# A change to a kernel

A Trainium2 kernel in Tile. Each change is traced through the code before it is run; then its result is given, and at the end why.

## The inputs

From the reference program:

~~~python
kernel_name = 'mk_prb_d1_jaxref_r4_5d60d1'
~~~

The reference program's inputs, by name, type and shape:

~~~text
L0_attn_x: float32 [2, 4096, 512]
L0_attn_W_to_kv: float32 [128, 512]
L0_attn_W_compress: float32 [64, 128]
L0_attn_ln_gamma: float32 [64]
L0_attn_ln_beta: float32 [64]
L0_attn_W_q_comp: float32 [64, 64]
L0_attn_W_kv_comp: float32 [128, 64]
L0_attn_W_comp2lat: float32 [128, 64]
L0_attn_W_out_res: float32 [512, 128]
L0_attn_b_out_res: float32 [512]
L0_ffn_router_w: float32 [16, 512]
L0_ffn_gate_w: float32 [16, 512, 256]
L0_ffn_up_w: float32 [16, 512, 256]
L0_ffn_down_w: float32 [16, 256, 512]
L0_ffn_shared_gate_w: float32 [512, 512]
L0_ffn_shared_up_w: float32 [512, 512]
L0_ffn_shared_down_w: float32 [512, 512]
~~~

## The kernel

This version passes the check below.

~~~python
from contextlib import ExitStack
import concourse.bass as bass
import concourse.tile as tile
from concourse import mybir
from concourse.masks import make_identity
from concourse._compat import with_exitstack
F32 = mybir.dt.float32
I32 = mybir.dt.int32
U32 = mybir.dt.uint32
AF = mybir.ActivationFunctionType
ALU = mybir.AluOpType
AX = mybir.AxisListType
DRAM = bass.MemoryType.DRAM
PSUM = bass.MemoryType.PSUM
SP = mybir.EngineType.SP
ORDERED = {mybir.EngineType.PE, mybir.EngineType.DVE, mybir.EngineType.Activation}
P = 128
NB, T, D = 2, 4096, 512
NTOK = NB * T
NT = NTOK // P
NG = NTOK // 512
GPB = T // 512
NPR = T // 256
NPA = 7
DC = 64
NE, FE, FS = 16, 256, 512
TOPK = 2
EPS = 1e-5
NEG = -1e30
SCALE = 1.0 / 8.0
SB = 256
NPF = -(-(NTOK * TOPK - NE * (SB - 1)) // SB)
NBLK = (NTOK * TOPK + NE * (P - 1)) // P
NSG = NBLK - 2 * NPF
NU = NPF + NSG
NSLOT = NBLK * P
WBUFS = 3
GBUFS = 6
@with_exitstack
def tile_mla_then_moe(
    ctx: ExitStack,
    tc: tile.TileContext,
    x: bass.AP,
    W_to_kv: bass.AP,
    W_compress: bass.AP,
    ln_gamma: bass.AP,
    ln_beta: bass.AP,
    W_q_comp: bass.AP,
    W_kv_comp: bass.AP,
    W_comp2lat: bass.AP,
    W_out_res: bass.AP,
    b_out_res: bass.AP,
    router_w: bass.AP,
    gate_w: bass.AP,
    up_w: bass.AP,
    down_w: bass.AP,
    shared_gate_w: bass.AP,
    shared_up_w: bass.AP,
    shared_down_w: bass.AP,
    rope: bass.AP,
    out: bass.AP,
):
    nc = tc.nc
    mm, tr = nc.tensor.matmul, nc.tensor.transpose
    V, S, G = nc.vector, nc.scalar, nc.gpsimd
    dram = ctx.enter_context(tc.tile_pool(name="dram", bufs=1, space=DRAM))
    xn_d = dram.tile([NTOK, D + TOPK], F32, name="xn_d")
    acc_d = dram.tile([NTOK, D], F32, name="acc_d")
    y_d = dram.tile([NSLOT, D], F32, name="y_d")
    ps = ctx.enter_context(tc.tile_pool(name="ps", bufs=2, space=PSUM))
    def psA(name):
        return ps.tile([P, 2, 512], F32, tag="A", name=name)
    def psB(name):
        return ps.tile([P, 512], F32, tag="B", name=name)
    def psO(name, second=False):
        return ps.tile([P, 512], F32, tag="T" if second else "O", name=name, bufs=1)
    keep = ctx.enter_context(tc.tile_pool(name="keep", bufs=1))
    def kept(shape, dtype, name):
        return keep.tile(shape, dtype, tag=name, name=name)
    ident = kept([P, P], F32, "ident")
    make_identity(nc, ident)
    eps_t = kept([P, 1], F32, "eps_t")
    G.memset(eps_t, EPS)
    mask = kept([P, 512], F32, "mask")
    G.memset(mask, 0.0)
    G.affine_select(out=mask[:, 384:512], in_=mask[:, 384:512], compare_op=ALU.is_ge, fill=NEG,
                    base=0, pattern=[[-1, P]], channel_multiplier=1)
    qT = [kept([P, 512], F32, f"qT{h}") for h in range(GPB)]
    kT = [kept([P, 512], F32, f"kT{h}") for h in range(GPB)]
    vv = [kept([P, NB, 4, DC], F32, f"vv{h}") for h in range(GPB)]
    WO = kept([P, D], F32, "WO")
    rl = kept([P, NB, 2 * NPR], F32, "rl")
    pos_all = kept([P, TOPK, NT], U32, "pos_all")
    pos = [pos_all[:, k] for k in range(TOPK)]
    table = kept([P, NBLK], U32, "table")
    choice = kept([P, NBLK], F32, "choice")
    eb = kept([1, NU], I32, "eb")
    iot = kept([P, NBLK], F32, "iot")
    G.iota(iot, pattern=[[1, NBLK]], base=0, channel_multiplier=0, allow_small_or_imprecise_dtypes=True)
    at = ctx.enter_context(tc.tile_pool(name="at", bufs=2))
    tb = ctx.enter_context(tc.tile_pool(name="rt", bufs=1))
    ones = tb.tile([P, P], F32, name="ones")
    G.memset(ones, 1.0)
    tri = tb.tile([P, P], F32, name="tri")
    G.memset(tri, 1.0)
    G.affine_select(out=tri, in_=tri, compare_op=ALU.is_gt, fill=0.0, base=0,
                    pattern=[[1, P]], channel_multiplier=-1)
    oh = [tb.tile([P, NT, NE], F32, name=f"oh{k}") for k in range(TOPK)]
    ranks = tb.tile([P, TOPK, NT], F32, name="ranks")
    rank = [ranks[:, k] for k in range(TOPK)]
    run = tb.tile([P, NE], F32, name="run0")
    G.memset(run, 0.0)
    tok = tb.tile([P, TOPK, NT], F32, name="tok")
    pid = tb.tile([P, 1], F32, name="pid")
    G.iota(pid, pattern=[[1, 1]], base=0, channel_multiplier=1, allow_small_or_imprecise_dtypes=True)
    G.iota(tok, pattern=[[1, TOPK], [TOPK * P, NT]], base=0, channel_multiplier=TOPK, allow_small_or_imprecise_dtypes=True)
    ft2 = tb.tile([P, 1], F32, name="ft2")
    code = tb.tile([P, NE], F32, name="code")
    sums = [tb.tile([P, 2, NE], F32, name=f"sums{u}") for u in range(2)]
    codes = tb.tile([P, TOPK, NT], F32, name="codes")
    lo = tb.tile([P, TOPK, NT], F32, name="lo")
    hi = tb.tile([P, TOPK, NT], F32, name="hi")
    def offsets():
        cnt_i = tb.tile([P, NE], I32, name="cnt_i")
        V.tensor_copy(cnt_i, run)
        V.tensor_scalar(cnt_i, cnt_i, SB.bit_length() - 1, None, ALU.logical_shift_right)
        fr = tb.tile([P, 2, NE], F32, name="fr")
        V.tensor_copy(fr[:, 0, :], cnt_i)
        rem = tb.tile([P, NE], F32, name="rem")
        V.scalar_tensor_tensor(rem, fr[:, 0, :], -float(SB), run, ALU.mult, ALU.add)
        V.tensor_scalar(cnt_i, rem, float(P - 1), None, ALU.add)
        V.tensor_scalar(cnt_i, cnt_i, P.bit_length() - 1, None, ALU.logical_shift_right)
        V.tensor_copy(fr[:, 1, :], cnt_i)
        ca, cb = sums
        V.tensor_copy(ca, fr)
        s = 1
        while s < NE:
            V.tensor_copy(cb[:, :, 0:s], ca[:, :, 0:s])
            V.tensor_tensor(cb[:, :, s:], ca[:, :, s:], ca[:, :, 0:NE - s], ALU.add)
            ca, cb = cb, ca
            s *= 2
        V.tensor_scalar(ft2, ca[:, 0, NE - 1:NE], 2.0, None, ALU.mult)
        exc = tb.tile([P, 2, NE], F32, name="exc")
        V.tensor_tensor(exc, ca, fr, ALU.subtract)
        V.scalar_tensor_tensor(code, fr[:, 0, :], 128.0, exc[:, 0, :], ALU.mult, ALU.add)
        off = tb.tile([P, NE], F32, name="off")
        V.scalar_tensor_tensor(off, fr[:, 0, :], -2.0, exc[:, 1, :], ALU.mult, ALU.add)
        V.tensor_scalar(off, off, ft2, None, ALU.add)
        V.scalar_tensor_tensor(code, code, 256.0, off, ALU.mult, ALU.add)
        sums[:] = [ca, cb]
    def offsets_of_tokens():
        for k in range(TOPK):
            (V if k == 0 else G).tensor_tensor(oh[k], oh[k], code.unsqueeze(1).to_broadcast([P, NT, NE]), ALU.mult)
        for k in range(TOPK):
            V.tensor_reduce(codes[:, k, :], oh[k], AX.X, ALU.add)
    def slots():
        ci = tb.tile([P, TOPK, NT], U32, name="ci")
        V.tensor_copy(ci, codes)
        part = tb.tile([P, TOPK, NT], U32, name="part")
        field = []
        for shift, bits in ((15, 7), (8, 7), (0, 8)):
            V.tensor_scalar(part, ci, shift, (1 << bits) - 1, ALU.logical_shift_right, ALU.bitwise_and)
            f_k = tb.tile([P, TOPK, NT], F32, name=f"field{shift}")
            V.tensor_copy(f_k, part)
            field.append(f_k)
        fF, fA, fB = field
        V.scalar_tensor_tensor(fF, fF, float(SB), ranks, ALU.mult, ALU.is_le)
        V.scalar_tensor_tensor(fB, fA, -2.0, fB, ALU.mult, ALU.add)
        V.tensor_tensor(fB, fB, fF, ALU.mult)
        V.scalar_tensor_tensor(fA, fA, float(SB), ranks, ALU.mult, ALU.add)
        V.scalar_tensor_tensor(fA, fB, float(P), fA, ALU.mult, ALU.add)
        V.tensor_copy(pos_all, fA)
        V.tensor_scalar(part, pos_all, P - 1, None, ALU.bitwise_and)
        V.tensor_copy(lo, part)
        V.tensor_scalar(part, pos_all, 7, None, ALU.logical_shift_right)
        V.tensor_copy(hi, part)
    def experts_of_units():
        fb = tb.tile([P, 1], F32, name="fb")
        V.tensor_scalar(fb, pid, float(NPF), None, ALU.add)
        V.scalar_tensor_tensor(fb, pid, 2.0, fb, ALU.mult, ALU.min)
        ends = tb.tile([P, 2 * NE], F32, name="ends")
        V.tensor_scalar(ends[:, 0:NE], sums[0][:, 0, :], 2.0, None, ALU.mult)
        V.tensor_scalar(ends[:, NE:], sums[0][:, 1, :], ft2, None, ALU.add)
        V.tensor_scalar(ends, ends, fb, None, ALU.is_le)
        eu = tb.tile([P, 1], F32, name="eu")
        V.tensor_reduce(eu, ends, AX.X, ALU.add)
        over = tb.tile([P, 1], F32, name="over")
        V.tensor_tensor(over, fb, ft2, ALU.is_ge)
        V.scalar_tensor_tensor(eu, over, -float(NE), eu, ALU.mult, ALU.add)
        V.tensor_scalar(eu, eu, float(NE - 1), None, ALU.min)
        return eu
    def experts_to_row(eu):
        pt = psB("pt_eu")
        tr(pt[0:1, 0:P], eu, ident)
        V.tensor_copy(eb, pt[0:1, 0:NU])
    with tc.tile_pool(name="p1w", bufs=1) as pw:
        gam = pw.tile([P, 1], F32, name="gam")
        bet = pw.tile([P, 1], F32, name="bet")
        RC = pw.tile([P, 4, NE + DC], F32, name="RC")
        Wqk = pw.tile([P, P], F32, name="Wqk")
        Wqk_r = pw.tile([P, P], F32, name="Wqk_r")
        WvT = pw.tile([P, DC], F32, name="WvT")
        b_bc = pw.tile([P, D], F32, name="b_bc")
        Wg = pw.tile([P, 4, FS], F32, name="Wg")
        Wu = pw.tile([P, 4, FS], F32, name="Wu")
        Wd = pw.tile([P, 4, D], F32, name="Wd")
        with tc.tile_pool(name="pro", bufs=1) as pro:
            rw = pro.tile([NE, D], F32, name="rw")
            S.dma_start(out=rw, in_=router_w)
            wtk = pro.tile([P, D], F32, name="wtk")
            S.dma_start(out=wtk, in_=W_to_kv)
            wcm = pro.tile([DC, P], F32, name="wcm")
            S.dma_start(out=wcm, in_=W_compress)
            wqk = pro.tile([P, 2, DC], F32, name="wqk")
            wv = pro.tile([DC, 2, DC], F32, name="wv")
            wcl = pro.tile([P, 2, DC], F32, name="wcl")
            for u in range(2):
                S.dma_start(out=wqk[0:DC, u, :], in_=W_q_comp)
                S.dma_start(out=wqk[DC:P, u, :], in_=W_kv_comp[0:DC, :])
                S.dma_start(out=wv[:, u, :], in_=W_kv_comp[DC:P, :])
                S.dma_start(out=wcl[:, u, :], in_=W_comp2lat)
                S.dma_start(out=gam[u * DC:(u + 1) * DC, :], in_=ln_gamma.unsqueeze(1))
                S.dma_start(out=bet[u * DC:(u + 1) * DC, :], in_=ln_beta.unsqueeze(1))
            wor = pro.tile([P, 4, P], F32, name="wor")
            S.dma_start(out=wor, in_=W_out_res.rearrange("(c p) l -> p c l", p=P))
            G.dma_start(out=Wg, in_=shared_gate_w.rearrange("(c p) f -> p c f", p=P))
            G.dma_start(out=Wu, in_=shared_up_w.rearrange("(c p) f -> p c f", p=P))
            G.dma_start(out=Wd, in_=shared_down_w.rearrange("(c p) f -> p c f", p=P))
            S.dma_start(out=b_bc, in_=b_out_res.partition_broadcast(P))
            pt = psB("pt_rw")
            for c in range(4):
                tr(pt[:, c * NE:(c + 1) * NE], rw[:, c * P:(c + 1) * P], ident[:NE, :NE])
            V.tensor_copy(RC[:, :, 0:NE], pt[:, 0:4 * NE].rearrange("p (c e) -> p c e", e=NE))
            pt = psB("pt_wcm")
            tr(pt[:, 0:DC], wcm, ident[:DC, :DC])
            wcmT = pro.tile([P, DC], F32, name="wcmT")
            V.tensor_copy(wcmT, pt[:, 0:DC])
            pt = psB("pt_wc")
            for c in range(4):
                mm(out=pt[:, c * DC:(c + 1) * DC], lhsT=wtk[:, c * P:(c + 1) * P], rhs=wcmT,
                   start=True, stop=True)
            V.tensor_copy(RC[:, :, NE:], pt[:, 0:4 * DC].rearrange("p (c e) -> p c e", e=DC))
            pt = psB("pt_qk")
            tr(pt[:, 0:P], wqk.rearrange("p u d -> p (u d)"), ident)
            tr(pt[:, P:P + DC], wv.rearrange("p u d -> p (u d)"), ident[:DC, :DC])
            V.tensor_copy(Wqk, pt[:, 0:P])
            V.tensor_copy(WvT, pt[:, P:P + DC])
            for h in (0, DC):
                V.tensor_scalar(Wqk_r[:, h:h + 32], Wqk[:, h + 32:h + 64], -1.0, None, ALU.mult)
                V.tensor_copy(Wqk_r[:, h + 32:h + 64], Wqk[:, h:h + 32])
            pt = psB("pt_wor")
            for c in range(4):
                tr(pt[:, c * P:(c + 1) * P], wor[:, c, :], ident)
            wsum = pro.tile([P, D], F32, name="wsum")
            V.tensor_tensor(wsum, pt, wtk, ALU.add)
            pt = psB("pt_wo")
            mm(out=pt, lhsT=wcl.rearrange("p u d -> p (u d)"), rhs=wsum, start=True, stop=True)
            V.tensor_copy(WO, pt)
        with tc.tile_pool(name="p1", bufs=2) as p1:
            def load_x(g):
                t = p1.tile([P, 4, D], F32, tag="x", name=f"x{g}")
                nc.sync.dma_start(
                    out=t, in_=x[g * 512:(g + 1) * 512, :].rearrange("(i p) d -> p i d", p=P)
                )
                return t
            def rstd_of(mv, n, name):
                r = p1.tile([P, n], F32, tag="rstd", name=name, bufs=4)
                S.activation(r, mv[:, :, 1], AF.Sqrt, bias=eps_t)
                V.reciprocal(r, r)
                return r
            def front(g, xt):
                st = p1.tile([P, 4, 6], F32, tag="st", name=f"st{g}")
                mv = p1.tile([P, 4, 2], F32, tag="mv", name=f"mv{g}")
                for i in range(4):
                    V.bn_stats(st[:, i, :], xt[:, i, :])
                    V.bn_aggr(mv[:, i, :], st[:, i, :])
                r = rstd_of(mv, 4, f"rx{g}")
                xn = p1.tile([P, 4, D + TOPK], F32, tag="xn", name=f"xn{g}")
                for i in range(4):
                    V.tensor_scalar(xn[:, i, 0:D], xt[:, i, :], mv[:, i, 0:1], r[:, i:i + 1],
                                    ALU.subtract, ALU.mult)
                G.tensor_tensor(xt, xt, b_bc.unsqueeze(1).to_broadcast([P, 4, D]), ALU.add)
                return (xn,)
            def rank_of(g, idx8):
                nonlocal run
                j = slice(g * 4, g * 4 + 4)
                idf = p1.tile([P, 4, TOPK], F32, tag="idf", name=f"idf{g}")
                V.tensor_copy(idf, idx8[:, :, 0:TOPK])
                for k in range(TOPK):
                    V.tensor_tensor(oh[k][:, j, :], iot[:, 0:NE].unsqueeze(1).to_broadcast([P, 4, NE]),
                                    idf[:, :, k:k + 1].to_broadcast([P, 4, NE]), ALU.is_equal)
                both = p1.tile([P, 4, NE], F32, tag="both", name=f"both{g}")
                G.tensor_tensor(both, oh[0][:, j, :], oh[1][:, j, :], ALU.add)
                pt = psB(f"prk{g}")
                for u, W in enumerate((tri, ones)):
                    mm(out=pt[:, u * 64:(u + 1) * 64], lhsT=W, rhs=both.rearrange("p i e -> p (i e)"),
                       start=True, stop=True)
                sl = p1.tile([P, 4, NE], F32, tag="sl", name=f"sl{g}")
                for i in range(4):
                    V.tensor_tensor(sl[:, i, :], pt[:, i * NE:(i + 1) * NE], run, ALU.add)
                    nxt = tb.tile([P, NE], F32, tag="run", name=f"run{g}_{i}", bufs=3)
                    V.tensor_tensor(nxt, pt[:, 64 + i * NE:64 + (i + 1) * NE], run, ALU.add)
                    run = nxt
                for k in range(TOPK):
                    t = p1.tile([P, 4, NE], F32, tag="rkt", name=f"rkt{g}_{k}")
                    G.tensor_tensor(t, oh[k][:, j, :], sl, ALU.mult)
                    V.tensor_reduce(rank[k][:, j], t, AX.X, ALU.add)
            def group(g, xt, xn, cn, ahead):
                xnT = p1.tile([P, 4, 512], F32, tag="xnT", name=f"xnT{g}", bufs=1)
                for c in range(4):
                    pt = psB(f"pt{g}_{c}")
                    for i in range(4):
                        tr(pt[:, i * P:(i + 1) * P], xn[:, i, c * P:(c + 1) * P], ident)
                    (S.copy if c % 2 else V.tensor_copy)(xnT[:, c, :], pt)
                plc = psO(f"plc{g}")
                lc = plc.rearrange("p (i f) -> p i f", f=P)
                for i in range(4):
                    for c in range(4):
                        mm(out=lc[:, i, 0:NE + DC], lhsT=xnT[:, c, i * P:(i + 1) * P], rhs=RC[:, c, :],
                           start=(c == 0), stop=(c == 3))
                lg = p1.tile([P, 4, NE], F32, tag="lg", name=f"lg{g}")
                V.tensor_copy(lg, lc[:, :, 0:NE])
                st = p1.tile([P, 4, 6], F32, tag="st", name=f"stc{g}")
                mv = p1.tile([P, 4, 2], F32, tag="mv", name=f"mvc{g}")
                for i in range(4):
                    V.bn_stats(st[:, i, :], lc[:, i, NE:NE + DC])
                    V.bn_aggr(mv[:, i, :], st[:, i, :])
                r = rstd_of(mv, 4, f"rc{g}")
                b = g // GPB
                for i in range(4):
                    V.tensor_scalar(cn[:, i, b, :], lc[:, i, NE:NE + DC], mv[:, i, 0:1], r[:, i:i + 1],
                                    ALU.subtract, ALU.mult)
                top8 = p1.tile([P, 4, 8], F32, tag="top8", name=f"top8{g}")
                idx8 = p1.tile([P, 4, 8], U32, tag="idx8", name=f"idx8{g}")
                for i in range(4):
                    V.max(out=top8[:, i, :], in_=lg[:, i, :])
                    V.max_index(out=idx8[:, i, :], in_max=top8[:, i, :], in_values=lg[:, i, :])
                dl = p1.tile([P, 4, 1], F32, tag="dl", name=f"dl{g}")
                V.tensor_tensor(dl, top8[:, :, 1:2], top8[:, :, 0:1], ALU.subtract)
                S.activation(dl, dl, AF.Exp)
                ww = p1.tile([P, 4, 1], F32, tag="ww", name=f"ww{g}")
                V.tensor_scalar(ww, dl, 1.0, None, ALU.add)
                V.reciprocal(ww, ww)
                V.tensor_copy(xn[:, :, D:D + 1], ww)
                V.tensor_tensor(xn[:, :, D + 1:D + 2], dl, ww, ALU.mult)
                nxt = ahead()
                nc.sync.dma_start(
                    out=xn_d[g * 512:(g + 1) * 512, :].rearrange("(i p) d -> p i d", p=P), in_=xn
                )
                hT = p1.tile([P, 4, 512], F32, tag="hT", name=f"hT{g}", bufs=1)
                for f in range(4):
                    gu = psA(f"gu{g}_{f}")
                    for u, W in enumerate((Wg, Wu)):
                        for c in range(4):
                            mm(out=gu[:, u, :], lhsT=W[:, c, f * P:(f + 1) * P], rhs=xnT[:, c, :],
                               start=(c == 0), stop=(c == 3))
                    sg = p1.tile([P, 512], F32, tag="sg", name=f"sg{g}_{f}")
                    S.activation(sg, gu[:, 0, :], AF.Silu)
                    V.tensor_tensor(hT[:, f, :], sg, gu[:, 1, :], ALU.mult)
                rank_of(g, idx8)
                ac = p1.tile([P, 4, D], F32, tag="ac", name=f"ac{g}", bufs=1)
                for i in range(4):
                    pd = psO(f"pd{g}_{i}", second=(i % 2 == 0))
                    for f in range(4):
                        mm(out=pd, lhsT=hT[:, f, i * P:(i + 1) * P], rhs=Wd[:, f, :],
                           start=(f == 0), stop=(f == 3))
                    V.tensor_tensor(ac[:, i, :], pd, xt[:, i, :], ALU.add)
                nc.sync.dma_start(
                    out=acc_d[g * 512:(g + 1) * 512, :].rearrange("(i p) d -> p i d", p=P), in_=ac
                )
                if nxt is None:
                    offsets()
                    eu.append(experts_of_units())
                    offsets_of_tokens()
                    slots()
                return nxt
            eu = []
            def project(h, cn):
                cs = p1.tile([P, 2, 512], F32, tag="cs", name=f"cs{h}")
                nc.sync.dma_start(out=cs, in_=rope[:, :, h * 512:(h + 1) * 512])
                pt = psB(f"ptc{h}")
                for i in range(4):
                    tr(pt[:, i * P:(i + 1) * P], cn[:, i].rearrange("p b d -> p (b d)"), ident)
                chT = p1.tile([P, 512], F32, tag="chT", name=f"chT{h}")
                V.tensor_scalar(chT, pt, gam, bet, ALU.mult, ALU.add)
                for w, dst in ((0, qT[h]), (DC, kT[h])):
                    qk = psA(f"qk{h}_{w}")
                    for u, W in enumerate((Wqk, Wqk_r)):
                        for b in range(NB):
                            e = slice(b * DC, (b + 1) * DC)
                            mm(out=qk[e, u, :], lhsT=W[e, w:w + DC], rhs=chT[e, :], start=True, stop=True)
                    ro = p1.tile([P, 2, 512], F32, tag="ro", name=f"ro{h}_{w}")
                    V.tensor_tensor(ro, qk, cs, ALU.mult)
                    G.tensor_tensor(dst, ro[:, 0, :], ro[:, 1, :], ALU.add)
                pv = psA(f"pv{h}")
                for i in range(4):
                    for b in range(NB):
                        e = slice(b * DC, (b + 1) * DC)
                        mm(out=pv[:, b, i * DC:(i + 1) * DC], lhsT=chT[e, i * P:(i + 1) * P],
                           rhs=WvT[e, :], start=True, stop=True)
                S.copy(vv[h].rearrange("p b i d -> p b (i d)"), pv[:, :, 0:4 * DC])
            seq = [b * GPB + h for h in range(GPB) for b in range(NB)]
            x_first = load_x(seq[0])
            cur = (x_first, *front(seq[0], x_first))
            cn = None
            for n, g in enumerate(seq):
                def ahead(n=n):
                    if n + 1 == len(seq):
                        return None
                    t = load_x(seq[n + 1])
                    return (t, *front(seq[n + 1], t))
                if g < GPB:
                    cn = p1.tile([P, 4, NB, DC], F32, tag="cn", name=f"cn{g}")
                cur = group(g, *cur, cn, ahead)
                if g >= GPB:
                    project(g - GPB, cn)
            experts_to_row(eu.pop())
    waiting = []
    def exps(n, upto=None):
        while waiting and (n > 0 or (upto is not None and any(k <= upto for k, _ in waiting))):
            waiting.pop(0)[1]()
            n -= 1
    def bank_pair(name):
        t = psA(name)
        return t[:, 0, :], t[:, 1, :]
    def score_steps(E_tile, p, banks=bank_pair):
        rows = ([], [])
        steps = []
        for i in range(2):
            qb = 2 * p + i
            n = (qb + 1) * P
            nch = (n + 511) // 512
            mx = at.tile([P, NB, 8], F32, tag="mx", name=f"mx{qb}", bufs=4)
            sm = at.tile([P, NB, 4], F32, tag="sm", name=f"sm{qb}", bufs=4)
            nb = at.tile([P, NB], F32, tag="nb", name=f"nb{qb}", bufs=4)
            def chunk(c, i=i, qb=qb, n=n, nch=nch, mx=mx, sm=sm, nb=nb):
                w = min(512, n - c * 512)
                if c % 2 == 0:
                    rows[i].append(E_tile(p, f"E{qb}_{c}"))
                E = rows[i][c // 2]
                sc = banks(f"s{qb}_{c}")
                q = qT[p // 2][:, (qb % 4) * P:(qb % 4 + 1) * P]
                for b in range(NB):
                    e = slice(b * DC, (b + 1) * DC)
                    mm(out=sc[b][:, 0:w], lhsT=q[e, :], rhs=kT[c][e, 0:w], start=True, stop=True)
                o = (c % 2) * 512
                for b in range(NB):
                    dst, m = E[:, b, o:o + w], mx[:, b, c:c + 1]
                    if c == nch - 1:
                        V.tensor_tensor_reduce(out=dst, in0=sc[b][:, 0:w], in1=mask[:, 512 - w:], scale=SCALE,
                                               scalar=NEG, op0=ALU.add, op1=ALU.max, accum_out=m)
                    else:
                        V.tensor_scalar(dst, sc[b][:, 0:w], SCALE, None, ALU.mult, ALU.max, accum_out=m)
                if c < nch - 1:
                    return
                V.tensor_reduce(nb, mx[:, :, 0:nch], AX.X, ALU.max, negate=True)
                def piece(c, b, last):
                    w = min(1024, n - c * 1024)
                    E = rows[i][c][:, b, 0:w]
                    S.activation(E, E, AF.Exp, bias=nb[:, b:b + 1], accum_out=sm[:, b, c:c + 1])
                    if last:
                        r = rl[:, :, qb]
                        V.tensor_reduce(r, sm[:, :, 0:len(rows[i])], AX.X, ALU.add)
                        V.reciprocal(r, r)
                for c in range(len(rows[i])):
                    for b in range(NB):
                        last = c == len(rows[i]) - 1 and b == NB - 1
                        waiting.append(((p, c), lambda c=c, b=b, last=last: piece(c, b, last)))
            for c in range(nch):
                steps.append(lambda c=c, chunk=chunk: chunk(c))
        return rows, steps
    def attention(E_tile, first, last, rows, extras, alternate, E_read=lambda t: None):
        late = []
        def products(p, oT, eTs, n):
            for j, (eT, q0) in eTs:
                for b in range(NB):
                    mm(out=oT[b * DC:(b + 1) * DC, q0:256], lhsT=vv[j // 4][:, b, j % 4, :],
                       rhs=eT[:, b, q0:], start=(j == 0), stop=(j == n - 1))
            if eTs[-1][0] == n - 1:
                V.tensor_copy(qT[p // 2][:, (p % 2) * 256:(p % 2 + 1) * 256], oT[:, 0:256])
        for p in range(first, last):
            nxt, steps = score_steps(E_tile, p + 1) if p + 1 < last else (None, [])
            oT = psO(f"oT{p}", alternate and p % 2 == 1)
            more = extras(p)
            n, M = 2 * p + 2, p + 1
            early = max(1, M - 2)
            for m in range(M):
                exps(0, (p, (2 * m + 1) // 8))
                eTs = []
                for u in range(2):
                    j = 2 * m + u
                    i0 = 1 if j == n - 1 else 0
                    pt = psB(f"et{p}_{j}")
                    for b in range(NB):
                        for i in range(i0, 2):
                            tr(pt[:, b * 256 + i * P:b * 256 + (i + 1) * P],
                               rows[i][j // 8][:, b, (j % 8) * P:(j % 8 + 1) * P], ident)
                    if j % 8 == 7 or j == n - 1:
                        for i in range(2):
                            E_read(rows[i][j // 8])
                    eT = at.tile([P, NB, 256], F32, tag="eT", name=f"eT{p}_{j}", bufs=5)
                    (V.tensor_copy if u == 1 and alternate and m % 3 == 0 else S.copy)(
                        eT[:, :, i0 * P:], pt.rearrange("p (b q) -> p b q", b=NB)[:, :, i0 * P:])
                    eTs.append((j, (eT, i0 * P)))
                for f in more[len(more) * m // M:len(more) * (m + 1) // M]:
                    f()
                if m < early:
                    for f in steps[len(steps) * m // early:len(steps) * (m + 1) // early]:
                        f()
                exps(2)
                if late:
                    late.pop()()
                late.append(lambda p=p, oT=oT, eTs=eTs, n=n: products(p, oT, eTs, n))
            rows = nxt
        late.pop()()
    ring_k = ctx.enter_context(tc.tile_pool(name="rk", bufs=4))
    on_way = tc.tile_pool(name="wx", bufs=1)
    wx = on_way.__enter__()
    ring_a = tc.tile_pool(name="ra", bufs=4)
    ra_ = ring_a.__enter__()
    def E_of(pool, name):
        return pool.tile([P, NB, 1024], F32, tag="E", name=name)
    def E_first(p, name):
        return E_of(ring_k if p % 2 or p == 0 else ra_, name)
    assert NPA % 2 == 1
    in_order = tc.manual_schedule(engines=ORDERED)
    in_order.__enter__()
    rows, todo = score_steps(E_first, 0)
    for f in todo:
        f()
    exps(9)
    ptab = psO("ptab", second=True)
    def fill_table(n):
        j, k = n // TOPK * 4, n % TOPK
        ol = ra_.tile([P, 4, P], F32, tag="ol", name=f"ol{n}", bufs=3)
        V.tensor_tensor(ol, iot[:, 0:P].unsqueeze(1).to_broadcast([P, 4, P]),
                        lo[:, k, j:j + 4].unsqueeze(2).to_broadcast([P, 4, P]), ALU.is_equal)
        oht = ra_.tile([P, 4, NBLK], F32, tag="oht", name=f"oht{n}", bufs=3)
        V.tensor_tensor(oht, iot.unsqueeze(1).to_broadcast([P, 4, NBLK]),
                        hi[:, k, j:j + 4].unsqueeze(2).to_broadcast([P, 4, NBLK]), ALU.is_equal)
        G.tensor_tensor(oht, oht, tok[:, k, j:j + 4].unsqueeze(2).to_broadcast([P, 4, NBLK]), ALU.mult)
        tabled.append((ol, oht))
    tabled = []
    fills = NT // 4 * TOPK
    def add_table(n):
        ol, oht = tabled[n]
        for i in range(4):
            mm(out=ptab[:, 0:NBLK], lhsT=ol[:, i, :], rhs=oht[:, i, :], start=(n == 0 and i == 0),
               stop=(n == fills - 1 and i == 3))
    units = []
    for n in range(NPF):
        units.append((n, [2 * n, 2 * n + 1]))
        if n < NSG:
            units.append((NPF + n, [2 * NPF + n]))
    flow = [(u, blk) for u, blks in units for blk in blks]
    steps2 = [flow[n:n + 2] for n in range(0, len(flow), 2)]
    weights = {}
    gathered = {}
    def fetch(u):
        e = nc.values_load(
            eb[0:1, u:u + 1], engines=[SP], min_val=0, max_val=NE - 1,
            skip_runtime_bounds_check_because="a count of at most 16 flags, held to 15 on the chip",
        )
        k = len(weights) % (WBUFS + 1)
        pool, bufs = (wx, WBUFS) if k < WBUFS else (ex, 1)
        wgu = pool.tile([P, 4, 2 * FE], F32, tag="wgu", name=f"wgu{u}", bufs=bufs)
        wdn = pool.tile([P, 2, D], F32, tag="wdn", name=f"wdn{u}", bufs=bufs)
        nc.sync.dma_start(
            out=wgu[:, :, 0:FE],
            in_=gate_w[bass.ds(e, 1), :, :].rearrange("e (c p) f -> p (e c) f", p=P))
        nc.sync.dma_start(
            out=wgu[:, :, FE:],
            in_=up_w[bass.ds(e, 1), :, :].rearrange("e (c p) f -> p (e c) f", p=P))
        nc.sync.dma_start(
            out=wdn,
            in_=down_w[bass.ds(e, 1), :, :].rearrange("e (c p) f -> p (e c) f", p=P))
        weights[u] = wgu, wdn
    def fetch_for(t, upto=NU):
        todo = steps2[t] if upto == NU else units[:upto]
        for u, _ in todo:
            if u not in weights:
                fetch(u)
    def gather_for(t):
        for _, n in steps2[t] if t < len(steps2) else []:
            x_n = wx.tile([P, D + TOPK], F32, tag="xg", name=f"xg{n}", bufs=GBUFS)
            G.indirect_dma_start(
                out=x_n, out_offset=None, in_=xn_d,
                in_offset=bass.IndirectOffsetOnAxis(ap=table[:, n:n + 1], axis=0))
            gathered[n] = x_n
    def table_done():
        both = tb.tile([P, NBLK], U32, name="both")
        V.tensor_copy(both, ptab[:, 0:NBLK])
        V.tensor_scalar(table, both, 1, None, ALU.logical_shift_right)
        V.tensor_scalar(both, both, 1, None, ALU.bitwise_and)
        V.tensor_copy(choice, both)
    filling = [lambda: fill_table(0), lambda: fill_table(1), lambda: fetch_for(0, WBUFS)]
    for n in range(fills):
        if n + 2 < fills:
            filling.append(lambda n=n: fill_table(n + 2))
        filling.append(lambda n=n: add_table(n))
    filling += [table_done, lambda: [gather_for(t) for t in range(GBUFS // 2)]]
    macros = NPA * (NPA + 1) // 2 - NPA
    def fill(p):
        k = len(filling)
        done = p * (p + 1) // 2
        return filling[k * done // macros:k * (done + p + 1) // macros]
    attention(E_first, 0, NPA, rows, fill, False)
    ring_a.__exit__(None, None, None)
    with tc.tile_pool(name="ex", bufs=2) as ex:
        fetch_for(1)
        xts = {}
        acts = {}
        slot_w = {}
        def x_T(t):
            xt = ex.tile([P, 2, 4, P], F32, tag="xt", name=f"xt{t}")
            for v, (_, n) in enumerate(steps2[t]):
                x_n = gathered.pop(n)
                pt = psB(f"pxt{n}")
                for c in range(4):
                    tr(pt[:, c * P:(c + 1) * P], x_n[:, c * P:(c + 1) * P], ident)
                V.tensor_copy(xt[:, v].rearrange("p c t -> p (c t)"), pt)
                w = ex.tile([P, 1], F32, tag="sw", name=f"sw{n}", bufs=10)
                V.tensor_tensor(w, x_n[:, D + 1:D + 2], x_n[:, D:D + 1], ALU.subtract)
                V.scalar_tensor_tensor(w, w, choice[:, n:n + 1], x_n[:, D:D + 1], ALU.mult, ALU.add)
                slot_w[n] = w
            xts[t] = xt
        def gate_up(t):
            xt = xts.pop(t)
            pg = psA(f"pg{t}")
            h = ex.tile([P, 2, FE], F32, tag="h", name=f"eh{t}")
            for v, (u, n) in enumerate(steps2[t]):
                for c in range(4):
                    mm(out=pg[:, v, :], lhsT=xt[:, v, c, :], rhs=weights[u][0][:, c, :],
                       start=(c == 0), stop=(c == 3))
            for v, (_, n) in enumerate(steps2[t]):
                sg = ex.tile([P, FE], F32, tag="sg", name=f"esg{n}")
                S.activation(sg, pg[:, v, 0:FE], AF.Silu)
                V.tensor_tensor(h[:, v, :], sg, pg[:, v, FE:], ALU.mult)
            acts[t] = h
        def h_T(t):
            h = acts[t]
            w = len(steps2[t])
            pt = psO(f"pht{t}", second=(t % 2 == 1))
            for v in range(w):
                for c in range(2):
                    k = v * 2 + c
                    tr(pt[:, k * P:(k + 1) * P], h[:, v, c * P:(c + 1) * P], ident)
            hT = ex.tile([P, 4, P], F32, tag="ehT", name=f"ehT{t}")
            V.tensor_copy(hT[:, 0:2 * w].rearrange("p c t -> p (c t)"), pt[:, 0:w * FE])
            acts[t] = hT
        def down(t):
            hT = acts.pop(t)
            py = psA(f"py{t}")
            for v, (u, n) in enumerate(steps2[t]):
                for c in range(2):
                    mm(out=py[:, v, :], lhsT=hT[:, v * 2 + c, :], rhs=weights[u][1][:, c, :],
                       start=(c == 0), stop=(c == 1))
            for v, (_, n) in enumerate(steps2[t]):
                y = ex.tile([P, D], F32, tag="y", name=f"y{n}", bufs=4)
                S.activation(y, py[:, v, :], AF.Copy, scale=slot_w.pop(n))
                S.dma_start(out=y_d[n * P:(n + 1) * P, :], in_=y)
        rows, todo = score_steps(E_first, NPA, lambda name: [psB(f"{name}_{b}") for b in range(NB)])
        half = len(todo) // 2
        t0 = len(steps2) - 6 - len(todo)
        for t in range(2):
            x_T(t)
        for t in range(len(steps2) + 1):
            if t < len(steps2):
                fetch_for(min(t + 2, len(steps2) - 1))
                if t:
                    gather_for(t - 1 + GBUFS // 2)
                gate_up(t)
            if t0 <= t < t0 + len(todo):
                todo[t - t0]()
            if t:
                down(t - 1)
            if t >= t0 + half:
                exps(1)
            if t + 2 < len(steps2):
                x_T(t + 2)
            if t < len(steps2):
                h_T(t)
    on_way.__exit__(None, None, None)
    rb_ = ctx.enter_context(tc.tile_pool(name="rb", bufs=8))
    fin = ctx.enter_context(tc.tile_pool(name="fin", bufs=2))
    live = []
    def E_rest(p, name):
        pool = rb_ if sum(t[0] is rb_ for t in live) < 8 else ring_k
        t = E_of(pool, name)
        live.append((pool, t))
        return t
    def E_read(t):
        live[:] = [e for e in live if e[1] is not t]
    parts = {}
    def load_parts(p):
        if p >= NPR:
            return
        tiles = {}
        for i in range(2):
            for b in range(NB):
                j = b * (NT // NB) + 2 * p + i
                t = fin.tile([P, D], F32, tag="ac", name=f"fac{j}", bufs=12)
                nc.sync.dma_start(out=t, in_=acc_d[j * P:(j + 1) * P, :])
                tiles[i, b] = j, t
        for k in range(TOPK):
            for j, t in tiles.values():
                G.indirect_dma_start(
                    out=t, out_offset=None, in_=y_d,
                    in_offset=bass.IndirectOffsetOnAxis(ap=pos[k][:, j:j + 1], axis=0),
                    compute_op=ALU.add)
        parts[p] = tiles
    def combine(p, i):
        if i == 0:
            load_parts(p + 2)
        qb = 2 * p + i
        po = psA(f"po{qb}")
        for b in range(NB):
            e = slice(b * DC, (b + 1) * DC)
            mm(out=po[:, b, :], lhsT=qT[p // 2][e, (qb % 4) * P:(qb % 4 + 1) * P], rhs=WO[e, :],
               start=True, stop=True)
        for b in range(NB):
            j, a = parts[p][i, b]
            V.scalar_tensor_tensor(a, po[:, b, :], rl[:, b, qb:qb + 1], a, ALU.mult, ALU.add)
            nc.sync.dma_start(out=out[j * P:(j + 1) * P, :], in_=a)
    due = {}
    for c in range(NPR - 1):
        for i in range(2):
            due[6 + 7 * c + 3 * i] = (c, i)
    ends = {p: (p + 1) * (p + 2) // 2 - NPA * (NPA + 1) // 2 for p in range(NPA, NPR)}
    assert all(7 * c + 6 >= ends.get(c, 0) for c in range(NPR - 1)) and max(due) < ends[NPR - 1]
    def sums_of(p):
        first = ends[p] - (p + 1)
        return [lambda x=x: combine(*due[x]) if x in due else None for x in range(first, ends[p])]
    live += [(ring_k, t) for r in rows for t in r]
    for p in range(2):
        load_parts(p)
    attention(E_rest, NPA, NPR, rows, sums_of, True, E_read)
    for i in range(2):
        combine(NPR - 1, i)
    in_order.__exit__(None, None, None)
_INS = [
    'L0_attn_x', 'L0_attn_W_to_kv', 'L0_attn_W_compress', 'L0_attn_ln_gamma', 'L0_attn_ln_beta',
    'L0_attn_W_q_comp', 'L0_attn_W_kv_comp', 'L0_attn_W_comp2lat', 'L0_attn_W_out_res',
    'L0_attn_b_out_res', 'L0_ffn_router_w', 'L0_ffn_gate_w', 'L0_ffn_up_w', 'L0_ffn_down_w',
    'L0_ffn_shared_gate_w', 'L0_ffn_shared_up_w', 'L0_ffn_shared_down_w',
]
def _rope():
    import numpy as np
    inv = (np.float32(1.0) / np.float32(10000.0) ** (np.arange(0, DC, 2, dtype=np.float32) / np.float32(DC))).astype(np.float32)
    f = np.arange(T, dtype=np.float32)[None, :] * inv[:, None]
    c, s = np.cos(f), np.sin(f)
    return np.ascontiguousarray(np.stack([np.tile(c, (4, 1)), np.tile(s, (4, 1))], axis=1).astype(np.float32))
def kernel(**inputs):
    import numpy as np
    import concourse.bacc as bacc
    from concourse.bass_utils import run_bass_kernel_spmd as run
    nc = bacc.Bacc("TRN2", target_bir_lowering=False, num_devices=1)
    given = {name: np.ascontiguousarray(inputs[name]) for name in _INS}
    shape = given['L0_attn_x'].shape
    given['L0_attn_x'] = given['L0_attn_x'].reshape(NTOK, D)
    given['rope'] = _rope()
    arrays, args = {}, []
    for name, a in given.items():
        arrays[f"in_{name}_dram"] = a
        args.append(nc.dram_tensor(f"in_{name}_dram", a.shape, mybir.dt.from_np(a.dtype), kind="ExternalInput").ap())
    args.append(nc.dram_tensor("out_0_dram", (NTOK, D), F32, kind="ExternalOutput").ap())
    with tile.TileContext(nc) as tc:
        tile_mla_then_moe(tc, *args)
    r = run(nc, [arrays], core_ids=[0])
    return r.results[0]["out_0_dram"].reshape(shape)
~~~

## The check

Each version is built for the chip and then run in the instruction-level simulator with its race detector on. The run must end, and the outputs must be finite and agree with the reference within bounds. A version can fail by a data race, a semaphore race, a deadlock, NaN or inf, wrong values, a read of memory that it has not written, or a refusal by the build. The simulator fills memory that was never written with NaN and refuses most reads of bytes that still belong to an earlier tile. Tile gives a tile its slot at its first write; tiles of one tag take their slots in the order in which the code first writes them, while other ready work may be reordered; a deadlock over slots is found when the kernel is built. The race detector takes semaphore waits and drains, with what follows from them, as order. Queue order serves between TensorE's matmuls and transposes, except in the row-tile case below; on another engine it does not order a compute instruction's write after an earlier compute instruction's read, whatever the distance. It also counts as data races, when nothing orders them, two engines on one PSUM bank and 32-partition quadrant, reads included; two matmuls from different row tiles of one tiling mode into one bank and quadrant; and two Pool instructions in which different Q7 cores both read or both write the same 16 partitions, the cores being counted from each operand's start partition. A wait on an engine's compute instruction covers its earlier compute instructions. Most reads of SBUF or PSUM bytes last written under another tensor's name are refused, padding included.

## Change 1, to the kernel above

~~~diff
--- before.py
+++ after.py
@@ -423,6 +423,8 @@
     def bank_pair(name):
         t = psA(name)
         return t[:, 0, :], t[:, 1, :]
+    def two_banks(name):
+        return [psB(f"{name}_{u}") for u in range(2)]
     def score_steps(E_tile, p, banks=bank_pair):
         rows = ([], [])
         steps = []
@@ -469,48 +471,66 @@
             for c in range(nch):
                 steps.append(lambda c=c, chunk=chunk: chunk(c))
         return rows, steps
-    def attention(E_tile, first, last, rows, extras, alternate, E_read=lambda t: None):
+    H = P // 2
+    def attention(E_tile, first, last, rows, extras, banks, copies, E_read=lambda t: None):
         late = []
-        def products(p, oT, eTs, n):
-            for j, (eT, q0) in eTs:
+        def turn(p, js, eT, n):
+            pt = banks(f"et{p}_{js[0]}")
+            for u, j in enumerate(js):
                 for b in range(NB):
-                    mm(out=oT[b * DC:(b + 1) * DC, q0:256], lhsT=vv[j // 4][:, b, j % 4, :],
-                       rhs=eT[:, b, q0:], start=(j == 0), stop=(j == n - 1))
-            if eTs[-1][0] == n - 1:
-                V.tensor_copy(qT[p // 2][:, (p % 2) * 256:(p % 2 + 1) * 256], oT[:, 0:256])
+                    for i in range(1 if j == n - 1 else 0, 2):
+                        o = u * 256 + (b * 2 + i) * H
+                        for h in range(2):
+                            e = slice(h * H, (h + 1) * H)
+                            tr(pt[h][:, o:o + H],
+                               rows[i][j // 8][e, b, (j % 8) * P:(j % 8 + 1) * P], ident[e, e])
+            for h in range(2):
+                copy = copies()
+                dst = eT.rearrange("p u h b i q -> p (u h) (b i q)")
+                if js[1] < n - 1:
+                    copy(dst[:, h:h + 3:2, :], pt[h].rearrange("p (u c) -> p u c", u=2))
+                else:
+                    copy(dst[:, h, :], pt[h][:, 0:256])
+                    copy(eT[:, 1, h, :, 1, :],
+                         pt[h][:, 256:].rearrange("p (b i q) -> p b i q", b=NB, i=2)[:, :, 1, :])
+        def products(p, oT, js, eT, n):
+            for u, j in enumerate(js):
+                for b in range(NB):
+                    o, e = oT[b * DC:(b + 1) * DC, 0:256], eT[:, u, :, b]
+                    if j == n - 1:
+                        o, e = o.rearrange("d (h i q) -> d h i q", h=2, i=2)[:, :, 1], e[:, :, 1]
+                    else:
+                        e = e.rearrange("p h i q -> p h (i q)")
+                    mm(out=o, lhsT=vv[j // 4][:, b, j % 4, :], rhs=e, start=(j == 0), stop=(j == n - 1))
+            if js[-1] == n - 1:
+                V.tensor_copy(
+                    qT[p // 2][:, (p % 2) * 256:(p % 2 + 1) * 256].rearrange("d (i h q) -> d i h q", i=2, h=2),
+                    oT[:, 0:256].rearrange("d (h i q) -> d i h q", h=2, i=2))
         for p in range(first, last):
-            nxt, steps = score_steps(E_tile, p + 1) if p + 1 < last else (None, [])
-            oT = psO(f"oT{p}", alternate and p % 2 == 1)
+            nxt, steps = score_steps(E_tile, p + 1, bank_pair) if p + 1 < last else (None, [])
+            oT = psO(f"oT{p}")
             more = extras(p)
             n, M = 2 * p + 2, p + 1
             early = max(1, M - 2)
             for m in range(M):
-                exps(0, (p, (2 * m + 1) // 8))
-                eTs = []
-                for u in range(2):
-                    j = 2 * m + u
-                    i0 = 1 if j == n - 1 else 0
-                    pt = psB(f"et{p}_{j}")
-                    for b in range(NB):
-                        for i in range(i0, 2):
-                            tr(pt[:, b * 256 + i * P:b * 256 + (i + 1) * P],
-                               rows[i][j // 8][:, b, (j % 8) * P:(j % 8 + 1) * P], ident)
+                js = [2 * m, 2 * m + 1]
+                exps(0, (p, js[1] // 8))
+                eT = at.tile([P, 2, 2, NB, 2, H], F32, tag="eT", name=f"eT{p}_{m}", bufs=2)
+                turn(p, js, eT, n)
+                for j in js:
                     if j % 8 == 7 or j == n - 1:
                         for i in range(2):
                             E_read(rows[i][j // 8])
-                    eT = at.tile([P, NB, 256], F32, tag="eT", name=f"eT{p}_{j}", bufs=5)
-                    (V.tensor_copy if u == 1 and alternate and m % 3 == 0 else S.copy)(
-                        eT[:, :, i0 * P:], pt.rearrange("p (b q) -> p b q", b=NB)[:, :, i0 * P:])
-                    eTs.append((j, (eT, i0 * P)))
                 for f in more[len(more) * m // M:len(more) * (m + 1) // M]:
-                    f()
+                    if f:
+                        f()
                 if m < early:
                     for f in steps[len(steps) * m // early:len(steps) * (m + 1) // early]:
                         f()
                 exps(2)
                 if late:
                     late.pop()()
-                late.append(lambda p=p, oT=oT, eTs=eTs, n=n: products(p, oT, eTs, n))
+                late.append(lambda p=p, oT=oT, js=js, eT=eT, n=n: products(p, oT, js, eT, n))
             rows = nxt
         late.pop()()
     ring_k = ctx.enter_context(tc.tile_pool(name="rk", bufs=4))
@@ -525,7 +545,7 @@
     assert NPA % 2 == 1
     in_order = tc.manual_schedule(engines=ORDERED)
     in_order.__enter__()
-    rows, todo = score_steps(E_first, 0)
+    rows, todo = score_steps(E_first, 0, bank_pair)
     for f in todo:
         f()
     exps(9)
@@ -599,12 +619,12 @@
             filling.append(lambda n=n: fill_table(n + 2))
         filling.append(lambda n=n: add_table(n))
     filling += [table_done, lambda: [gather_for(t) for t in range(GBUFS // 2)]]
-    macros = NPA * (NPA + 1) // 2 - NPA
+    blocks_a = NPA * (NPA + 1) // 2 - NPA
     def fill(p):
         k = len(filling)
         done = p * (p + 1) // 2
-        return filling[k * done // macros:k * (done + p + 1) // macros]
-    attention(E_first, 0, NPA, rows, fill, False)
+        return filling[k * done // blocks_a:k * (done + p + 1) // blocks_a]
+    attention(E_first, 0, NPA, rows, fill, two_banks, lambda: S.copy)
     ring_a.__exit__(None, None, None)
     with tc.tile_pool(name="ex", bufs=2) as ex:
         fetch_for(1)
@@ -659,7 +679,7 @@
                 y = ex.tile([P, D], F32, tag="y", name=f"y{n}", bufs=4)
                 S.activation(y, py[:, v, :], AF.Copy, scale=slot_w.pop(n))
                 S.dma_start(out=y_d[n * P:(n + 1) * P, :], in_=y)
-        rows, todo = score_steps(E_first, NPA, lambda name: [psB(f"{name}_{b}") for b in range(NB)])
+        rows, todo = score_steps(E_first, NPA, two_banks)
         half = len(todo) // 2
         t0 = len(steps2) - 6 - len(todo)
         for t in range(2):
@@ -709,6 +729,17 @@
                     in_offset=bass.IndirectOffsetOnAxis(ap=pos[k][:, j:j + 1], axis=0),
                     compute_op=ALU.add)
         parts[p] = tiles
+    turns = [0, 0]
+    def copies():
+        turns[1] += 1
+        return V.tensor_copy if turns[1] % 5 == 0 else S.copy
+    def bank_of_three(name):
+        got = []
+        for b in range(NB):
+            k = turns[0] % 3
+            got.append(psO(f"{name}_{b}", True) if k == 2 else psB(f"{name}_{b}"))
+            turns[0] += 1
+        return got
     def combine(p, i):
         if i == 0:
             load_parts(p + 2)
@@ -734,7 +765,7 @@
     live += [(ring_k, t) for r in rows for t in r]
     for p in range(2):
         load_parts(p)
-    attention(E_rest, NPA, NPR, rows, sums_of, True, E_read)
+    attention(E_rest, NPA, NPR, rows, sums_of, bank_of_three, copies, E_read)
     for i in range(2):
         combine(NPR - 1, i)
     in_order.__exit__(None, None, None)
~~~

### Trace

1. The diff, hunk by hunk.
- `two_banks`: two `psB` tiles (tag B, `bufs=2`) per call.
- `attention`: new `turn` transposes 64 query rows at a time into `pt[h]`. One `eT` of `[P,2,2,NB,2,H]` with `bufs=2` per step `m`. `products` uses views of `oT` and `eT`. `oT` is always tag O. An `if f` guard is added.
- `score_steps(E_first, 0, bank_pair)`: the default, written out.
- `macros` is renamed `blocks_a`. The first `attention` gets `two_banks` and `S.copy`.
- `score_steps(E_first, NPA, two_banks)`: the same two B tiles as the old lambda.
- `copies` and `bank_of_three`: engine choice, and banks rotating B, B, T.
- The last `attention` call passes these.

2. Transposes. The input `rows[i][j // 8][e, b, ...]` is [64,128] from partition 0 or 64, and `ident[e, e]` is [64,64] from the same partition. `ident[64:128, 64:128]` is an identity block. The output `pt[h][:, o:o + H]` is [128,64] fp32. `o = u*256 + (b*2+i)*64` gives 0, 64, 128, 192 for u=0 and 256 to 448 for u=1, ending at column 512, one bank. The layout is (u b i q).

3. Do two row tiles write one bank? The Trainium skill, PSUM page, warns that different row tiles may not write the same bank at once. `h=0` (rows 0–63) goes to `pt[0]` and `h=1` to `pt[1]`, two live tiles. Across calls the role of a bank changes. In `bank_of_three`, `turns[0]` 0,1 gives (B0,B1); 2,3 gives (T,B2); 4,5 gives (B3,T'). B2 takes B0's slot with h=1 where B0 had h=0, and T' has h=1 where T had h=0. Each new tile waits for the release of the old one, which depends on its `copy`, and the copy waited on the old tile's transposes. A semaphore chain therefore separates the two row tiles on each bank.

4. Copies. `dst` is [P,4,256] over (u h) and (b i q); h,b,i,q are contiguous in `eT`. `dst[:, h:h + 3:2, :]` picks 0,2 for h=0 and 1,3 for h=1, which are u=0,1 at that h; the stop is 4 at most. The source `p (u c)` is [P,2,256] and matches. On the last step (`js[1] == n-1`), u=1 skips i=0. `dst[:, h, :]` takes columns 0:256, all written since j=n-2 has both i. The second copy reads columns 320:384 and 448:512, which are `o` for u=1, i=1, b=0,1. Unwritten columns 256:320 and 384:448 are not read. `copy = copies()` is called once per h, so both reads of one bank run on one engine.

5. Rows read. For i=0, the E row has (2p+1)·128 columns, and j ≤ n-2 = 2p is inside. For i=1, j ≤ 2p+1. `exps(0, (p, js[1] // 8))` equals the old key, and both j of a step share `j // 8` because 2m is even. The `E_read` calls fire at the same j, after the transposes are traced.

6. Products. For j<n-1, `e` is [P,h,(i q)] = [128,2,128] with h step 256, 256 moving columns, so `oT` columns run (h i q). For j=n-1, `e[:, :, 1]` is [P,h,q] of `eT[:,1,:,b,1,:]`, the bytes the second copy wrote, and `o` is columns 64:128 and 192:256, the i=1 positions. Runs are 64 contiguous fp32. Accumulation: `start=(j == 0)` covers all 256 columns. b=0 uses partitions 0–63 and b=1 uses 64–127, different quadrants, so b=1's start does not clear b=0's bits. At p=0, n=2: j=0 full with start, then j=1 adds on i=1 only. The final copy views `qT` as (i h q) and `oT` permuted to d i h q, so query column i·128+h·64+q receives row h·64+q of block i. This is the layout `combine` reads through `(qb % 4) * P`.

7. Slots of `eT`, `bufs=2`. In step m: `turn(m)` writes eT(m), and `late.pop()` then issues products(m-1), reading eT(m-1). eT(m) needs the slot of eT(m-2), whose products were traced in step m-1, ahead of `turn(m)` on TensorE. At most two are live, also across the p boundary, where `late` holds one entry. `late.pop()()` empties it at the end of each call.

8. `oT` on tag O, `bufs=1`, without alternation. Does oT(p+1) wait on something queued behind it? Its first write is products(p+1, m=0), traced in step m=1. The last products of p and the VectorE copy out are traced in step m=0 of p+1, earlier on both queues. That copy needs only TensorE work traced before it. The first `attention` already kept `ptab` on T beside this order, and `two_banks` leaves T alone. In the second call T's earlier user `pht` is read by its copy into `ehT` inside the `ex` block.

9. B slots. In the first call each `turn` takes both B slots, and the previous pair is freed by `S.copy` instructions traced earlier, which depend only on work traced before them: the transposes, the products that free their `eT` slot, and ScalarE's earlier instructions. In the second call the order (B,B), (T,B), (B,T) reuses each slot only after a previous turn's copy. T appears once per call at most, since k=2 cannot occur twice in two consecutive counts. In the two calls, scores and `po` stay on tag A. PSUM remains A 4, B 2, O 1, T 1 = 8 banks. No cycle forms.

10. SBUF. Old `eT`: 5 × 2×256×4 = 10,240 B per partition. New: 2×2×2×2×64×4 = 4,096 B × 2 = 8,192 B, which is 2,048 B less.

11. Overwrite of `qT`. The copy into half `p % 2` happens at the same point as before, after the score matmuls of p that read those columns. Scores of p+1 read the other half or the next tile. `due` timing rests on the `more` slices, which are unchanged: `sums_of` returns lambdas, all truthy, so `if f` skips none. `combine(c)` at x = 6+7c or later comes at or after `ends[c]`. For c=7, x=55 against `ends[7]` = 8. For c=14, x=104 against `ends[14]` = 92, well after the late copy.

12. Engine neighbours. VectorE copies from `pt[h]` and ScalarE copies from `pt[1-h]` touch different banks and disjoint `eT` ranges, under Tile's tracking. Full-height `oT` matmuls go to bank O, apart from the half-height transposes. Operands are SBUF in, PSUM out, fp32, with at most three free dimensions after the partition.

13. Weighing. No fault was followed to a failure. The riskiest new access is a half-height transpose into a bank last written by the other row tile, in `bank_of_three`. It is closed by `copy(dst[:, h:h + 3:2, :], pt[h]...)`, whose completion releases the slot. Next in risk are the strided matmul output `o.rearrange(...)[:, :, 1]` and the transpose at partition 64, where a builder check cannot be seen in the printed lines; their shapes agree. The forecast is a pass.

Verdict before the run: it passes the check (chance of passing: 77 in 100).

### Result

The version passed the check. It also gave the right result on a Trainium2 chip.

## Why change 1 passed

A near version failed with a data race:

~~~text
PsumBankConflict: PSUM bank conflict (core 0): PE WRITE(et7_2_2_10457) and the earlier PE WRITE(et7_2_2_10457) both use PSUM bank 7, partitions 0-31, and nothing orders them: the earlier instruction is PE instruction #3981 and engine PE is only synchronized with PE instructions through #3961. PSUM collision: two Tensor Engine matmuls from different row tiles (stationary operands at SBUF partitions 64 and 0, tiling mode 64x128) write the same PSUM bank quadrant (partitions 0-127 and 0-127) without ordering. The PE array runs different row tiles of one tiling mode concurrently; on trn2 this is NRT error 1004 (PSUM_COLLISION) at 4 or more fp32 columns per matmul and silently wrong sums at 1-2 c [cut]
~~~

From that version to this one (the hunks that bear on the fault; 7 others are left out):

~~~diff
--- before.py
+++ after.py
@@ -471,53 +473,33 @@
         return rows, steps
     H = P // 2
-    PLACES = {
-        1: (((0, 0),), ((0, 1),)),
-        2: (((0, 0), (1, 0)), ((0, 1), (1, 1))),
-        3: (((0, 0), (1, 0)), ((0, 1), (2, 1)), ((1, 1), (2, 0))),
-    }
-    def attention(E_tile, first, last, rows, extras, at_once, pool, E_read=lambda t: None):
+    def attention(E_tile, first, last, rows, extras, banks, copies, E_read=lambda t: None):
         late = []
-        def turn(p, js, n, copy):
-            places = PLACES[len(js)]
-            banks = [psB(f"et{p}_{js[0]}_{k}") if k < 2 else psO(f"et{p}_{js[0]}_{k}", True)
-                     for k in range(len(places))]
-            at_ = {uh: (k, x * 256) for k, pl in enumerate(places) for x, uh in enumerate(pl)}
-            eT = pool.tile([P, at_once, 2, NB, 2, H], F32, tag="eT", name=f"eT{p}_{js[0]}", bufs=2)
+        def turn(p, js, eT, n):
+            pt = banks(f"et{p}_{js[0]}")
             for u, j in enumerate(js):
                 for b in range(NB):
                     for i in range(1 if j == n - 1 else 0, 2):
+                        o = u * 256 + (b * 2 + i) * H
                         for h in range(2):
-                            k, o = at_[u, h]
-                            o += (b * 2 + i) * H
                             e = slice(h * H, (h + 1) * H)
-                            tr(banks[k][:, o:o + H],
+                            tr(pt[h][:, o:o + H],
                                rows[i][j // 8][e, b, (j % 8) * P:(j % 8 + 1) * P], ident[e, e])
-            for k, pl in enumerate(places):
-                whole = [x for x, (u, _) in enumerate(pl) if js[u] != n - 1]
-                if len(whole) == 2:
-                    (u0, h0), (u1, h1) = pl
-                    a, z = u0 * 2 + h0, u1 * 2 + h1
-                    dst = eT.rearrange("p u h b i q -> p (u h) (b i q)")[:, a:z + 1:z - a, :]
-                    copy(k, dst, banks[k].rearrange("p (x c) -> p x c", x=2))
-                    continue
-                for x, (u, h) in enumerate(pl):
-                    i0 = 0 if x in whole else 1
-                    src = banks[k][:, x * 256:(x + 1) * 256].rearrange("p (b i q) -> p b i q", b=NB, i=2)
-                    if i0:
-                        copy(k, eT[:, u, h, :, 1, :], src[:, :, 1, :])
-                    else:
-                        copy(k, eT[:, u, h].rearrange("p b i q -> p (b i q)"),
-                             banks[k][:, x * 256:(x + 1) * 256])
-            return eT
+            for h in range(2):
+                copy = copies()
+                dst = eT.rearrange("p u h b i q -> p (u h) (b i q)")
+                if js[1] < n - 1:
+                    copy(dst[:, h:h + 3:2, :], pt[h].rearrange("p (u c) -> p u c", u=2))
+                else:
+                    copy(dst[:, h, :], pt[h][:, 0:256])
+                    copy(eT[:, 1, h, :, 1, :],
+                         pt[h][:, 256:].rearrange("p (b i q) -> p b i q", b=NB, i=2)[:, :, 1, :])
         def products(p, oT, js, eT, n):
             for u, j in enumerate(js):
-                i0 = 1 if j == n - 1 else 0
                 for b in range(NB):
-                    o = oT[b * DC:(b + 1) * DC, 0:256].rearrange("d (h i q) -> d h i q", h=2, i=2)
-                    e = eT[:, u, :, b]
-                    if i0:
-                        o, e = o[:, :, 1], e[:, :, 1]
+                    o, e = oT[b * DC:(b + 1) * DC, 0:256], eT[:, u, :, b]
+                    if j == n - 1:
+                        o, e = o.rearrange("d (h i q) -> d h i q", h=2, i=2)[:, :, 1], e[:, :, 1]
                     else:
-                        o, e = oT[b * DC:(b + 1) * DC, 0:256], e.rearrange("p h i q -> p h (i q)")
+                        e = e.rearrange("p h i q -> p h (i q)")
                     mm(out=o, lhsT=vv[j // 4][:, b, j % 4, :], rhs=e, start=(j == 0), stop=(j == n - 1))
             if js[-1] == n - 1:
@@ -751,4 +730,15 @@
                     compute_op=ALU.add)
         parts[p] = tiles
+    turns = [0, 0]
+    def copies():
+        turns[1] += 1
+        return V.tensor_copy if turns[1] % 5 == 0 else S.copy
+    def bank_of_three(name):
+        got = []
+        for b in range(NB):
+            k = turns[0] % 3
+            got.append(psO(f"{name}_{b}", True) if k == 2 else psB(f"{name}_{b}"))
+            turns[0] += 1
+        return got
     def combine(p, i):
         if i == 0:
~~~

The change splits each transpose into two row tiles, `e = slice(h * H, (h + 1) * H)`, whose operands start at partition 0 or 64. The check's text and the Trainium skill, PSUM page, state the rule: different row tiles of one tiling mode may not write one bank and quadrant unordered, and TensorE queue order does not serve there. `tr(pt[h][:, o:o + H], ...)` keeps it: each `h` has its own tile from `banks`. When `bank_of_three` hands a slot to the other `h`, the new tile waits for the old tile's `copy`, which waited for the old transposes.

The near version chose the bank through `at_[u, h]`. For three blocks the third entry of `PLACES` is `((1, 1), (2, 0))`, so the tile with k=2 received h=1 in columns 0:256 and then h=0 in columns 256:512, with no reader in between. The message names `et7_2_2` for both writes: p=7, `js[0]`=2, k=2. A tile with k=2 exists only for `PLACES[3]`, so this is a three-block step. Partitions "64 and 0" match those two entries. Disjoint columns do not help; the message gives error 1004 on trn2 for this width (the near version on the chip: not run).

The trace in hindsight. The forecast was right. Step 3 decided it: one tile per `h`, and the release through `copy` when a slot changes row tile. Step 9's phrase "reuses each slot only after a previous turn's copy" holds over all 108 turns of the second call: (B,T) followed by (B,B) gives three B tiles in two turns for two slots, so the third waits on the copy of the immediately preceding turn, which is still an earlier turn. The result settles the doubts of step 13 about the strided matmul output and the transpose at partition 64, on the build and on the chip.

To carry over. When a change splits TensorE transposes or matmuls into row tiles, list for every PSUM tile the start partitions of the operands that write it. A tile whose bank and quadrant get two different starts in one tiling mode, with no wait or explicit drain between them, collides, even in disjoint columns.
